# A change to a kernel

A Trainium2 kernel in raw Bass. Each change is traced through the code before it is run; then its result is given, and at the end why.

## The inputs

From the reference program:

~~~python
kernel_name = 'mk_gnn_preln_d1_gnn_r8_e717e5'
_drawn_inputs = setup_inputs
def setup_inputs(seed: int=0):
    np.random.seed(seed)
    _w = jnp.asarray
    def _rec_inputs():
        import jax
        import jax.numpy as jnp
        _gk = jax.random.key(seed)
        x = -0.0003713 + 1 * jax.random.normal(jax.random.fold_in(_gk, 1), (6250, 128), jnp.float32)
        _s = jax.random.randint(jax.random.fold_in(_gk, 2), (100000,), 0, 6250, jnp.int32)
        _d = jax.random.randint(jax.random.fold_in(_gk, 3), (100000,), 0, 6250, jnp.int32)
        _loop = jnp.arange(6250, dtype=jnp.int32)
        src = jnp.concatenate([_s, _d, _loop])
        dst = jnp.concatenate([_d, _s, _loop])
        _o = jnp.argsort(dst, stable=True)
        src = src[_o]
        dst = dst[_o]
        edge_attr_64 = 0.000155561 + 1.00019 * jax.random.normal(jax.random.fold_in(_gk, 11), (206250, 64), jnp.float32)
        return (x, src, dst, edge_attr_64)
    x, src, dst, edge_attr_64 = _rec_inputs()
    def _L0_gnn_setup():
        import jax, jax.numpy as jnp
        import numpy as np
        N, E, D, ED = (12500, 75000, 128, 64)
        RMS_EPS = 1.1920929e-07
        DEG_POWER = 0.5
        key = jax.random.key(seed)
        ks = jax.random.split(key, 12)
        s = 0.05
        return {'x': jax.random.normal(ks[0], (N, D), jnp.float32), 'edge_index': jax.random.randint(ks[1], (2, E), 0, N, jnp.int32), 'edge_attr': jax.random.normal(ks[2], (E, ED), jnp.float32), 'W1n': jax.random.normal(ks[3], (D, D), jnp.float32) * s, 'b1n': jnp.zeros((D,), jnp.float32), 'W2n': jax.random.normal(ks[4], (D, D), jnp.float32) * s, 'b2n': jnp.zeros((D,), jnp.float32), 'W1e': jax.random.normal(ks[5], (ED, D), jnp.float32) * s, 'b1e': jnp.zeros((D,), jnp.float32), 'W2e': jax.random.normal(ks[6], (D, D), jnp.float32) * s, 'b2e': jnp.zeros((D,), jnp.float32), 'gin_eps': jnp.float32(0.0), 'rms_w': jnp.ones((D,), jnp.float32)}
    _L0_gnn_all = _L0_gnn_setup()
    _L0_gnn_in = {k: v for k, v in _L0_gnn_all.items() if k in ('W1n', 'b1n', 'W2n', 'b2n', 'W1e', 'b1e', 'W2e', 'b2e', 'gin_eps', 'rms_w')}
    del _L0_gnn_all
    return {'x': x, 'src': src, 'dst': dst, 'edge_attr_64': edge_attr_64, 'L0_gnn_W1n': _L0_gnn_in['W1n'], 'L0_gnn_b1n': _L0_gnn_in['b1n'], 'L0_gnn_W2n': _L0_gnn_in['W2n'], 'L0_gnn_b2n': _L0_gnn_in['b2n'], 'L0_gnn_W1e': _L0_gnn_in['W1e'], 'L0_gnn_b1e': _L0_gnn_in['b1e'], 'L0_gnn_W2e': _L0_gnn_in['W2e'], 'L0_gnn_b2e': _L0_gnn_in['b2e'], 'L0_gnn_gin_eps': _L0_gnn_in['gin_eps'], 'L0_gnn_rms_w': _L0_gnn_in['rms_w']}
def setup_inputs(seed=0):
    import zlib
    import numpy as np
    out = dict(_drawn_inputs(seed))
    spreads = {'L0_gnn_b1n': (0.0, 1.396),
     'L0_gnn_b2n': (0.0, 0.606),
     'L0_gnn_b1e': (0.0, 2.0),
     'L0_gnn_b2e': (0.0, 2.0),
     'L0_gnn_rms_w': (1.0, 0.2)}
    factors = {'edge_attr_64': 8.0, 'L0_gnn_W1e': 8.0, 'L0_gnn_W2e': 3.995}
    for name, (base, spread) in spreads.items():
        noise = np.random.default_rng([zlib.crc32(name.encode()), seed]).standard_normal(out[name].shape)
        drawn = base * np.exp(spread * noise) if base else spread * noise
        out[name] = jnp.asarray(drawn.astype(out[name].dtype))
    for name, factor in factors.items():
        out[name] = (out[name] * factor).astype(out[name].dtype)
    return out
~~~

## The kernel

This version passes the check below. Parts that the changes do not touch are left out, as marked.

~~~python
import concourse.bass as bass
from concourse import mybir
from contextlib import ExitStack
F32 = mybir.dt.float32
F16 = mybir.dt.float16
BF16 = mybir.dt.bfloat16
I32 = mybir.dt.int32
I16 = mybir.dt.int16
ALU = mybir.AluOpType
ACT = mybir.ActivationFunctionType
AX = mybir.AxisListType
N, E, D, ED = 6250, 206250, 128, 64
NB = 128
NBLK = -(-N // NB)
# ... lines 15 to 35 stand in the diff
LOW_RUNS = [-(-256 * (LOOKS[p + 1] - LOOKS[p]) // (2 * LOW_ROWS)) * 2 for p in range(NPH)]
# ... lines 37 to 64 stand in the diff
XW = ROW + D
SLICE = 7
DVE_SLICES = 2
J = 2 * S
assert J * DT == S * TS and DC <= 128
DIV, SHIFT = 2675, 17
assert all(n * DIV >> SHIFT == n // NBLK and n * DIV < 2 ** 24 for n in range(NB * NBLK))
ACCW = N + 2 * WIN
ROWP = -(-S * LOW_STEP // 128)
MASKED = -4096.0
# ... lines 75 to 80 stand in the diff
    ctx = ExitStack()
    with ctx:
        def sb(name, shape, dt=F32):
            return ctx.enter_context(nc.sbuf_tensor(name, shape, dt))
        def sem(name, scope=ctx):
            return scope.enter_context(nc.semaphore(name))
        table = nc.dram_tensor("node_rows", (NP, ROW), F32).ap()
        s_kp = nc.dram_tensor("s_kp", (1, NBLK, NB), F32).ap()
        low_src = nc.dram_tensor("low_src", (128, ROWP), F16).ap()
        acc = sb("acc", [128, ACCW])
        t_words = sb("t_words", [128, NBLK * D])
        rel_s = sb("rel_s", [128, S, TS], I16)
        rel_d = sb("rel_d", [128, S, TD])
        lo_h = sb("lo_h", [128, S, TD], F16)
        iota_l = sb("iota_l", [128, 128, LB], F16)
        hi_f = sb("hi_f", [128, S, TD])
        code = sb("code", [128, S, TD])
        s_parts = sb("s_parts", [128, LK], F16)
        off = sb("off", [128, 3, S])
        base_f = sb("base_f", [1, 2 * S])
        base_i = sb("base_i", [1, 2 * S], I32)
        npass_i = sb("npass_i", [1, 2], I32)
# ... lines 103 to 108 stand in the diff
        w1n = sb("w1n", [D, D])
        w2n = sb("w2n", [D, D])
# ... lines 111 to 114 left out
        eps1 = sb("eps1", [128, 1])
        bias_split = sb("bias_split", [128, 2, 4 * D], BF16)
# ... lines 117 to 123 stand in the diff
        iota_h = sb("iota_h", [128, NBLK])
        idx = sb("idx", [128, S, TG], I32)
        part_f = sb("part_f", [128, 1])
        win_pos = sb("win_pos", [128, 2])
        ones = sb("ones", [128, 128])
        stat = sb("stat", [128, 6, NBLK])
# ... lines 130 to 135 left out
        extreme = sb("extreme", [128, 8])
        outside = sb("outside", [128, 8], BF16)
        arena = sb("arena", [128, 30100])
        bank2 = [ctx.enter_context(nc.psum_tensor(f"bank{2 * i}_{2 * i + 1}", [128, 1024], F32)) for i in range(4)]
        bank = [bank2[i // 2][:, i % 2 * 512:i % 2 * 512 + 512] for i in range(8)]
        T16 = t_words[:, :].bitcast(F16).rearrange("p (k f) -> p k f", k=NBLK)
# ... lines 142 to 180 left out
        halves = [(0, 4 * SLICE), (4 * SLICE, NBLK)]
        def per_node(ap, p0=0, p1=128):
# ... lines 183 to 191 stand in the diff
        loop.idx = idx
        loop.edge_rows = take(2, TG, XW).rearrange("p (u t w) -> p u t w", u=2, t=TG)
        attr_words = take(2 * TS // 2 * 128)
        loop.attr = attr_words.rearrange("p (u q e) -> p u q e", u=2, q=TS // 2)
        loop.early_s = attr_words[:, 0:EARLY * NB].rearrange("p (k n) -> p k n", n=NB)
        loop.early_rows = attr_words[:, EARLY * NB:EARLY * (NB + ROW)].rearrange("p (k d) -> p k d", d=ROW)
        epilogue_from = o[0]
# ... lines 199 to 205 stand in the diff
        loop.low_oh = take(2 * LB * 128 // 2).bitcast(F16).rearrange("p (u n t) -> p u n t", u=2, t=LB)
        loop.match_d = take(GW * TD // 2).bitcast(F16).rearrange("p (w t) -> p w t", t=TD)
        loop.match_g = take(GW * TG // 2).bitcast(F16).rearrange("p (w t) -> p w t", t=TG)
        loop.sel_d = take(TD, GW).rearrange("p (t w) -> p t w", t=TD)
        loop.sel_g = take(TG, GW).rearrange("p (t w) -> p t w", t=TG)
        loop.s_d = take(2, TD).rearrange("p (u t) -> p u t", u=2)
        loop.place = take(3, WIN).rearrange("p (a n) -> p a n", a=3)
        loop.sum_g = take(2 * D)
        loop.sum_d = take(D)
        loop.sum_x = take(D)
        loop.turned = take(2 * WIN)
        loop.picked = take(4 * NBLK)
# ... lines 218 to 225 left out
        def begin_sync(sp):
            sp.dma_start(dst_e.bitcast(I32), t["dst_e"]).then_inc(dst_in, 16)
            sp.dma_start(heads.bitcast(I32), t["heads"].broadcast_to((128, S * TS))).then_inc(heads_in, 16)
            sp.dma_start(head_off.bitcast(I32), t["head_off"]).then_inc(edge_in, 16)
            sp.dma_start(base_b.bitcast(I32), t["base"].broadcast_to((128, 2 * S))).then_inc(edge_in, 16)
# ... lines 231 to 266 left out
        def begin_scalar(act):
# ... lines 268 to 271 left out
            for j, (k0, k1) in enumerate(slices):
                if k0 >= halves[1][0]:
                    act.wait_ge(x_in[j], 16)
                    for k in range(k0, k1):
                        ins = nc.scalar.activation(rows[:, k, 1:ROW], x_sb[:, k, :], ACT.Copy, accum_out=stat[:, 0, k:k + 1])
            ins.then_inc(summed_x, 1)
            act.wait_ge(mean_ready, 1)
            for k in range(*halves[1]):
                ins = nc.scalar.activation(rows[:, k, 1:ROW], x_sb[:, k, :], ACT.Square, bias=stat[:, 1, k:k + 1],
                                           accum_out=stat[:, 2, k:k + 1])
            ins.then_inc(summed_sq, 1)
# ... lines 283 to 287 left out
            for j, (k0, k1) in enumerate(slices):
                for k in range(k0, k1):
                    ins = nc.scalar.activation(rows[:, k, 1:ROW], x_sb[:, k, :], ACT.Relu, bias=stat[:, 4, k:k + 1],
                                               scale=stat[:, 3, k:k + 1])
                ins.then_inc(normed, 1)
# ... lines 293 to 297 left out
            nc.scalar.activation(s_rows[0:NBLK, :], bank[3][0:NBLK, 0:NB], ACT.Copy).then_inc(s_kept, 1)
            act.wait_ge(scale_s, 1)
            for k in range(slices[DVE_SLICES][0], NBLK):
                nc.scalar.activation(scaled_rows[:, k, :], rows[:, k, 1:ROW], ACT.Copy, scale=stat[:, 0, k:k + 1]).then_inc(scaled_late, 1)
            for j, (k0, k1) in enumerate(slices):
# ... lines 303 to 307 left out
                if k1 * D > 2 * S * TS:
                    act.wait_ge(low_src_out, 16)
                nc.scalar.activation(T16[:, k0:k1, 0:D], scaled_rows[:, k0:k1, :], ACT.Copy).then_inc(high_part, 1)
        def begin_gpsimd(pool):
            def numbers(out, pattern, channel=0):
                nc.gpsimd.iota(out, pattern=pattern, base=0, channel_multiplier=channel,
# ... lines 314 to 320 stand in the diff
            numbers(iota_h[:, :], [[1, NBLK]])
            numbers(iota_c[:, :], [[1, CW]])
            numbers(iota_l[:, :, :], [[1, 128], [0, LB]])
            left = E - 1 - 128 * (TILES - 1)
            for out, ready in ((steps_of(rel, TS), rel_ready), (rel_s, rel_s_ready)):
                pool.wait_ge(ready, 1)
                nc.gpsimd.memset(out[:, S - SHORT:S, TS - 1:TS], MASKED).then_inc(masked, 1)
# ... lines 328 to 330 left out
                if ready is rel_ready:
                    pool.wait_ge(based, 1)
                    nc.gpsimd.memset(acc[:, :], 0.0).then_inc(acc_clear, 1)
# ... lines 334 to 336 left out
            pool.wait_ge(scaled_late, 2 * SLICE)
            pool.wait_ge(stored, 16)
# ... lines 339 to 347 stand in the diff
                pe.wait_ge(oh_ready, p + 1)
                for j in range(J):
                    mm = nc.tensor.matmul(bank[5][0:DC, j:j + 1], tile_oh[:, j, :, :].rearrange("p w t -> p (w t)"), ones_bf[:, 0:1],
                                          start=True, stop=True)
                mm.then_inc(counted, 1)
                pe.wait_ge(spread_ready, p + 1)
                for j in range(J):
                    mm = nc.tensor.matmul(bank[7][:, 0:NBLK], low_of[0:DC, :, j], high_of[0:DC, :, j], start=False, stop=j == J - 1,
                                          skip_group_check=True)
                mm.then_inc(placed, 1)
            pe.wait_ge(zeros_ready, 1)
            nc.tensor.matmul(bank[7][:, 0:NBLK], zeros_bf[:, :], zeros_bf[:, 0:NBLK], start=True, stop=True).then_inc(placed, 1)
# ... lines 360 to 364 left out
            nc.tensor.transpose(bank[3][0:NBLK, 0:NB], stat[:, 1, :], ident[:, :]).then_inc(s_turned, 1)
            pe.wait_ge(split_in, 16 * 12)
            pe.wait_ge(dve_done, 1)
        def begin_vector(v):
            n, n_roots = [0], [0]
            def step(ins):
                n[0] += 1
                ins.then_inc(dve, 1)
                v.wait_ge(dve, n[0])
            nc.vector.memset(ones_bf[:, :], 1.0)
            nc.vector.memset(outside[:, :], 0.0)
# ... lines 376 to 384 stand in the diff
            nc.vector.tensor_copy(tile_pos[:, :], pos_i[:, 1:2])
            nc.vector.tensor_copy(win_pos[:, 1:2], pos_i[:, 2:3])
            step(nc.vector.tensor_copy(stat[:, 5, 4:5], pos_i[:, 0:1]))
            nc.vector.scalar_tensor_tensor(out=win_pos[:, 0:1], in0=stat[:, 5, 4:5], scalar=-float(W), in1=part_f[:, :],
                                           op0=ALU.mult, op1=ALU.add)
# ... lines 390 to 402 left out
            nc.vector.tensor_tensor(off[:, 0:2, :], off_v[:, 0:2, :], base_v[:, 0:1, :].broadcast_to((128, 2, S)), ALU.subtract)
            step(nc.vector.tensor_tensor(off[:, 2, :], off_v[:, 2, :], base_v[:, 1, :], ALU.subtract))
            flat_o = off[:, :, :].rearrange("p a s -> p (a s)")
# ... lines 406 to 416 stand in the diff
                    ins = nc.vector.bn_stats(bn[:, k, :], x_sb[:, k, :])
                step(ins)
# ... lines 419 to 451 left out
            def offsets():
                inverse_root(stat[:, 3, :], stat[:, 2, :], stat[:, 0, :])
                nc.vector.tensor_tensor(stat[:, 4, :], stat[:, 1, :], stat[:, 3, :], ALU.mult).then_inc(scale_ready, 1)
            def inverse_root(root, of, a):
# ... lines 456 to 460 left out
                step(nc.vector.tensor_scalar(a, a, -0.5, 1.5, ALU.mult, ALU.add))
# ... lines 462 to 464 left out
            late = slice(*halves[1])
            v.wait_ge(summed_x, 1)
# ... lines 467 to 473 stand in the diff
            nc.vector.scalar_tensor_tensor(out=rel, in0=heads, scalar=penalty[:, 0:1], in1=rel, op0=ALU.mult,
                                           op1=ALU.add).then_inc(rel_ready, 1)
            nc.vector.tensor_scalar(nid_f[:, :], head_off[:, 3 * S:5 * S], fast[:, 0:1], tile_pos[:, 0:1], ALU.mult, ALU.add)
            v.wait_ge(masked, MASKS // 2)
            nc.vector.tensor_scalar(rel_d[:, :, :], steps_of(rel, TS)[:, :, 0:TD], MID, None, ALU.add).then_inc(npass_ready, 1)
            def degree_pass(p):
                m = [0]
                def pass_step(ins):
                    m[0] += 1
                    ins.then_inc(deg_step, 1)
# ... lines 484 to 487 left out
                for w in range(W):
                    ins = nc.vector.tensor_scalar(tile_oh[:, :, w, :], rel_t, float(w) - MID, None, ALU.is_equal)
                ins.then_inc(oh_ready, 1)
# ... lines 491 to 502 left out
                nc.vector.tensor_tensor(high_of[0:DC, :, :], high_of[0:DC, :, :],
                                        nid_h[0:DC, 2, :].unsqueeze(1).broadcast_to((DC, NBLK, J)), ALU.mult).then_inc(spread_ready, 1)
# ... lines 505 to 528 left out
            for (out, _), (a, h) in zip(by_group(rel_flat, heads), by_group(dst_e, heads)):
                ins = nc.vector.tensor_tensor(out, a, h, ALU.subtract)
# ... lines 531 to 571 left out
        begin_gpsimd(nc.gpsimd)
        begin_tensor(nc.tensor)
        begin_vector(nc.vector)
# ... lines 575 to 581 stand in the diff
             squared, ms_ready, rms_ready, inverse, normed, y_ready, stored) = split_sems(
                "h_turned weighted combined hidden_ps hidden_ready mlp_ps out_ready "
                "squared_out ms_ready rms_ready inverse normed_out y_ready stored_out", st)
            G = 4
            GROUPS = -(-NBLK // G)
            CHUNK = 2
# ... lines 588 to 603 left out
            def live(e):
                return 0 <= e < GROUPS
# ... lines 606 to 616 left out
            def _(pe):
                def turn_rows(e):
# ... lines 619 to 623 left out
                    for g in range(n):
                        mm = nc.tensor.transpose(hT_b[u][:, g, :], row(e * G + g), ident[:, :])
# ... lines 626 to 632 left out
                def mlp(e):
# ... lines 634 to 638 left out
                    for g in range(n):
                        mm = nc.tensor.matmul(mlp_b[u][:, g, :], hidT[:, u, g, :], w2n[:, :], start=False, stop=g == n - 1)
# ... lines 641 to 649 left out
            def _(act):
# ... lines 651 to 656 left out
                def square(e):
                    act.wait_ge(out_ready, e + 1)
                    for g in range(blocks(e)):
                        ins = nc.scalar.activation(squares[:, e % 2, g, :], row(e * G + g), ACT.Square,
                                                   accum_out=norm[:, 0, e % 4, g:g + 1])
                    ins.then_inc(squared, 1)
                def root(e):
                    here = norm[:, 1, e % 4, 0:blocks(e)]
# ... lines 665 to 674 left out
            def _(v):
# ... lines 676 to 681 left out
                def finish(e):
# ... lines 683 to 686 left out
                    for g in range(n):
                        out = row(e * G + g)
                        ins = nc.vector.scalar_tensor_tensor(out=out, in0=out, scalar=norm[:, 2, e % 4, g:g + 1], in1=rmsw_b[:, :],
# ... lines 690 to 732 left out
            def _(sp):
                def load(q):
                    here = slice(q * CHUNK * G, min(NBLK, (q + 1) * CHUNK * G))
                    sp.dma_start(s_b[:, here, :], s_kp[:, here, :].broadcast_to((128, here.stop - here.start, NB))).then_inc(s_in[q], 16)
                    sp.dma_start(rows_of(here.start, here.stop), per_node(table)[:, here, :]).then_inc(rows_in[q], 16)
                def load_x(q):
                    here = slice(q * CHUNK * G, min(NBLK, (q + 1) * CHUNK * G))
# ... lines 740 to 746 left out
                for e in range(GROUPS):
# ... lines 748 to 750 left out
                    if e * G < PREST:
                        p, k0, k1 = OUT_PARTS[-1][1], e * G, min(PREST, e * G + G)
                        sp.dma_start(t["out"][p * NBLK + k0:p * NBLK + k1, :].unsqueeze(0), x_sb[p:p + 1, k0:k1, :]).then_inc(stored, 16)
# ... lines 754 to 756 left out
def clear(nc, sems):
    nc.all_engine_barrier()
    engines = [nc.sync, nc.scalar, nc.vector, nc.gpsimd, nc.tensor]
    for i, s in enumerate(sems):
# ... lines 761 to 767 left out
def units(k):
    return (UNITS_D + UNITS_G)[k][1]
def pairs_of(p):
    first = sum(units(k) for k in range(PHASES[p][0])) // 2
# ... lines 772 to 777 stand in the diff
    for c in range(-1, S + 2):
        one(c, c % 2)
def encode(nc, part, code, hi_f, rel_d, inside, step):
    if part == 0:
        nc.vector.tensor_scalar(inside, rel_d[:, :, :], 0.0, None, ALU.is_ge)
        step(nc.vector.scalar_tensor_tensor(out=code[:, :, :], in0=hi_f[:, :, :], scalar=float(W), in1=rel_d[:, :, :],
                                            op0=ALU.mult, op1=ALU.add))
    if part == 1:
        step(nc.vector.scalar_tensor_tensor(out=inside, in0=rel_d[:, :, :], scalar=float(W), in1=inside, op0=ALU.is_lt, op1=ALU.mult))
    if part == 2:
        step(nc.vector.scalar_tensor_tensor(out=code[:, :, :], in0=code[:, :, :], scalar=1.0, in1=inside, op0=ALU.add, op1=ALU.mult))
    if part == 3:
        step(nc.vector.tensor_scalar(code[:, :, :], code[:, :, :], -1.0, None, ALU.add))
def column(c):
    return c if isinstance(c, int) else bass.ds(c, 1)
def load_numbers(sp, t, loop, loaded):
    sp.dma_start(loop.idx.rearrange("p s t -> p (s t)"), t["src_g"]).then_inc(loaded, 16)
def low_of_step(low_src, c):
    run = low_src.rearrange("p r -> (p r)")[c * LOW_STEP:(c + 1) * LOW_STEP]
    return run.unsqueeze(0).broadcast_to((128, LOW_STEP))
# ... lines 798 to 804 stand in the diff
    sel_d, sel_g, s_d, idx, place = loop.sel_d, loop.sel_g, loop.s_d, loop.idx, loop.place
    match_d, match_g = loop.match_d, loop.match_g
    sum_g, sum_d, sum_x, turned = loop.sum_g, loop.sum_d, loop.sum_x, loop.turned
    with ExitStack() as st:
# ... lines 809 to 814 left out
        codes_ready = known("codes_ready")
# ... lines 816 to 830 left out
        tile_ps = known("tile_ps")
        strip_ready = known("strip_ready")
        x_ps = known("x_ps")
        x_ready = known("x_ready")
# ... lines 835 to 843 left out
        pair_bank = bank2[2]
# ... lines 845 to 848 left out
        def pass_sync(sp):
            def one(c, u):
# ... lines 851 to 862 left out
                sp.dma_start(low_b[:, u, :], low_of_step(low_src, c)).then_inc(low_in[u], 16)
# ... lines 864 to 868 left out
            sp.dma_start(loop.early_s, s_kp[:, 0:EARLY, :].broadcast_to((128, EARLY, NB))).then_inc(early_in, 16)
            sp.dma_start(loop.early_rows, table.rearrange("(p k) d -> p k d", k=NBLK)[:, 0:EARLY, :]).then_inc(early_in, 16)
# ... lines 871 to 874 left out
        def pass_gpsimd(pool):
            def one(c, u):
                if not live(c):
                    return
                for i in range(UG):
                    if not (isinstance(c, int) and c < 2):
                        pool.wait_ge(summed_g, (c - 2) * UG + (i + 1))
# ... lines 882 to 891 stand in the diff
            steps(pool, one)
            for u in range(2):
# ... lines 894 to 896 left out
        def pass_tensor(pe):
            def edge_mlp(c, u, p):
# ... lines 899 to 907 left out
                for j, pair in enumerate(pairs):
                    for odd in range(2):
                        rowsof = slice(odd * ED, odd * ED + ED)
                        at = odd * 512 + j * D
                        mm = nc.tensor.matmul(z_bank[:, at:at + D], attr[rowsof, u, pair, :], w1e[rowsof, :],
                                              start=False, stop=j == len(pairs) - 1)
                mm.then_inc(z_ps, 1)
            def look(c, p):
                first, last = LOOKS[p], LOOKS[p + 1]
# ... lines 917 to 919 left out
                for k in range(first, last):
                    for j in range(2):
                        nth = 2 * (k - first) + j
                        at = nth * NBLK
                        for part in range(2):
                            mm = nc.tensor.matmul(look_ps[:, at:at + NBLK], low_t[:, (c * NPH + p) % RL, nth * 128:(nth + 1) * 128],
                                                  s_parts[:, part * NBLK:(part + 1) * NBLK], start=part == 0, stop=part == 1)
                mm.then_inc(looked, 1)
            def sum_dense(c, k):
                pe.wait_ge(sel_d_ready, c * UD + (k + 1))
                pe.wait_ge(r_ready, c * U + (k + 1))
                if k == 0 and not (isinstance(c, int) and c < 1):
                    pe.wait_ge(sum_d_ready, c)
                    pe.wait_ge(sum_g_ready, c)
# ... lines 934 to 940 stand in the diff
                pe.wait_ge(r_ready, c * U + (UD + i + 1))
                if i == 0:
                    pe.wait_ge(sum_d_ready, c + 1)
                first, n = UNITS_G[i]
                for g in range(n):
                    mm = nc.tensor.matmul(sum_g_ps[g * GW:(g + 1) * GW, :], sel_g[:, first + g, :], edge_rows[:, u, first + g, 1:XW],
                                          start=i == 0, stop=i == UG - 1, tile_position=(0, g * GW))
                mm.then_inc(summed_g, 1)
            def count_pair(c, u, p):
                pe.wait_ge(pair_ready, c * NA + (p + 1))
# ... lines 951 to 957 stand in the diff
                    pe.wait_ge(strip_ready, 2 * (c * NA + NA))
                    if not (isinstance(c, int) and c < 1):
                        pe.wait_ge(x_ready, c * 2)
                for k in range(k0, k1):
                    mm = nc.tensor.matmul(x_sum[0:XC, 0:2 * D], strip[:, u, k, :], T16[:, k, :],
                                          start=k == 0, stop=k == NBLK - 1)
                if k1 == NBLK:
                    mm.then_inc(x_ps, 1)
# ... lines 966 to 974 left out
            def window_gathered(c):
                pe.wait_ge(turned_ready, c + 1)
                nc.tensor.matmul(win_g, w2e[:, :], turned[:, WIN:2 * WIN], start=True, stop=False)
                nc.tensor.matmul(win_g, sum_g[:, 0:D], place[:, 2, :], start=False, stop=True).then_inc(win_g_ps, 1)
            def window_dense(c):
                pe.wait_ge(x_ready, c * 2 + 2)
                nc.tensor.matmul(win_d, w2e[:, :], turned[:, 0:WIN], start=True, stop=False)
                nc.tensor.matmul(win_d, sum_x[0:XC, :], place[0:XC, 0, :], start=False, stop=True).then_inc(win_d_ps, 1)
            def one(c, u):
                for p in range(NPH):
                    last = p == NPH - 1
# ... lines 986 to 988 left out
                        for i in range(UG):
                            sum_gathered(c - 1, 1 - u, i)
# ... lines 991 to 997 stand in the diff
                    if c == S and p == 0:
                        spread_rows(c - 1, 1 - u, 0, NBLK)
                    elif c < S and live(c - 1) and SPREAD_AT[p] < SPREAD_AT[p + 1]:
                        spread_rows(c - 1, 1 - u, SPREAD_AT[p], SPREAD_AT[p + 1])
# ... lines 1002 to 1011 left out
        def pass_scalar(act):
            def relu(c, u, k):
# ... lines 1014 to 1016 left out
                if k < UD:
                    first, n = UNITS_D[k]
                    if not (isinstance(c, int) and c < 1):
                        act.wait_ge(summed_d, (c - 1) * UD + (k + 1))
                    out = r_d[:, first:first + n, :]
                else:
                    first, n = UNITS_G[k - UD]
                    if not (isinstance(c, int) and c < 2):
                        act.wait_ge(summed_g, (c - 2) * UG + (k - UD + 1))
# ... lines 1026 to 1029 left out
            def keep_counts(c, u, p):
                for j in range(2):
                    act.wait_ge(tile_ps, 2 * (c * NA + p) + (j + 1))
                    if p == 0 and j == 0 and not (isinstance(c, int) and c < 2):
                        act.wait_ge(x_ps, c - 1)
                    tile = 2 * p + j
                    nc.scalar.activation(strip[:, u, :, tile * W:tile * W + W],
                                         pair_bank[:, j * 512:j * 512 + CW].rearrange("p (k w) -> p k w", w=W), ACT.Copy).then_inc(strip_ready, 1)
            def one(c, u):
# ... lines 1039 to 1045 left out
                if live(c - 1):
                    act.wait_ge(summed_d, c * UD)
# ... lines 1048 to 1050 left out
                for p in range(NPH):
# ... lines 1052 to 1056 left out
                    if live(c):
                        if p > 0:
                            keep_counts(c, u, 2 * p)
# ... lines 1060 to 1066 stand in the diff
                if p == 0 and c >= 2:
                    v.wait_ge(low_in[u], (c - u) * 8)
# ... lines 1069 to 1071 left out
                nc.vector.tensor_scalar(low_t[:, (c * NPH + p) % RL, 0:LOW_ROWS * run].rearrange("p (a r) -> p a r", a=LOW_ROWS),
                                        low_b[:, u, LOW_AT[p]:LOW_AT[p + 1]].rearrange("p (a r) -> p a r", a=LOW_ROWS)[:, :, 0:run],
                                        part_f[:, 0:1], None, ALU.is_equal).then_inc(low_t_ready, 1)
            def pair(c, u, p):
                if c * NA + p >= PB:
                    v.wait_ge(tile_ps, 2 * (c * NA + p - PB + 1))
                if 2 * p % LB == 0:
# ... lines 1079 to 1088 stand in the diff
                here = rel_s[:, column(c), first:first + n]
                return nc.vector.tensor_tensor(to, here.unsqueeze(1).broadcast_to((128, GW, n)), iota_r[:, :, 0:n], ALU.is_equal)
            def pick_s(c, u, k):
                v.wait_ge(looked, look_of(c * UL + k))
                for j in range(2):
                    at_slot, at = slice(2 * k + j, 2 * k + j + 1), (2 * (k % 2) + j) * NBLK
                    ins = nc.vector.scalar_tensor_tensor(
                        out=loop.picked[:, at:at + NBLK], in0=iota_h[:, :], scalar=hi_f[:, column(c), at_slot],
                        in1=look_ps[:, at:at + NBLK], op0=ALU.is_equal, op1=ALU.mult, accum_out=s_d[:, u, at_slot])
                ins.then_inc(s_ready, 1)
            def match_dense(c):
                match(match_d[:, :, :], c, 0, TD).then_inc(equal_d, 1)
            def scale_dense(c, u, j):
                first, n = UNITS_D[j]
                here = slice(first, first + n)
                v.wait_ge(s_ready, c * UL + UL)
                v.wait_ge(equal_d, c + 1)
                if not (isinstance(c, int) and c < 1):
                    v.wait_ge(summed_d, (c - 1) * UD + (j + 1))
                nc.vector.tensor_tensor(sel_d[:, here, :], match_d[:, :, here].rearrange("p w t -> p t w"),
                                        s_d[:, u, here].unsqueeze(2).broadcast_to((128, n, GW)), ALU.mult).then_inc(sel_d_ready, 1)
            def match_gathered(c):
                match(match_g[:, :, :], c, TD, TG).then_inc(equal_g, 1)
            def scale_gathered(c, u, i):
                first, n = UNITS_G[i]
                here = slice(first, first + n)
# ... lines 1115 to 1118 left out
                nc.vector.tensor_tensor(sel_g[:, here, :], match_g[:, :, here].rearrange("p w t -> p t w"),
                                        edge_rows[:, u, here, 0:1].broadcast_to((128, n, GW)), ALU.mult).then_inc(sel_g_ready, 1)
# ... lines 1121 to 1123 left out
            def add_windows(c):
# ... lines 1125 to 1128 left out
                nc.vector.tensor_tensor(acc[:, bass.ds(base_g, WIN)], acc[:, bass.ds(base_g, WIN)], win_g, ALU.add).then_inc(added, 1)
                v.wait_ge(added, c * 2 + 1)
                nc.vector.tensor_tensor(acc[:, bass.ds(base_d, WIN)], acc[:, bass.ds(base_d, WIN)], win_d, ALU.add).then_inc(added, 1)
            def keep_x(c):
# ... lines 1133 to 1139 stand in the diff
            def places(c):
# ... lines 1141 to 1147 stand in the diff
                n[0] += 1
                ins.then_inc(codes_ready, 1)
                v.wait_ge(codes_ready, n[0])
# ... lines 1151 to 1153 left out
            def one(c, u):
                for p in range(NPH):
                    last = p == NPH - 1
# ... lines 1157 to 1162 left out
                    if live(c + 1) and not last:
                        turn_low(c + 1, 1 - u, p + 1)
                    if live(c + 2) and last:
                        turn_low(c + 2, u, 0)
                    if live(c - 1) and p == 0:
# ... lines 1168 to 1174 stand in the diff
                    if live(c) and p == 1:
                        match_dense(c)
# ... lines 1177 to 1205 left out
def kernel(**inputs):
# ... lines 1207 to 1229 left out
    dense = src[tile_of_slot[:, :TD]]
# ... lines 1231 to 1258 left out
~~~

## The check

Each version is built for the chip and then run in the instruction-level simulator with its race detector on. The run must end, and the outputs must be finite and agree with the reference within bounds. A version can fail by a data race, a semaphore race, a deadlock, NaN or inf, wrong values, a read of memory that it has not written, or a refusal by the build. The simulator fills memory that was never written with NaN and refuses most reads of bytes that still belong to an earlier tile.

## Change 1, to the kernel above

~~~diff
--- before.py
+++ after.py
@@ -15,21 +15,21 @@
 NP = 128 * NBLK
 OUT_PARTS = [(0, 112), (112, N // NBLK)]
 PREST = N - N // NBLK * NBLK
-WIN = 128
-TD, TG = 18, 16
+WIN = 96
+TD, TG = 20, 16
 TS = TD + TG
-LOOKS = [0, 2, 4, 6, 8, 9]
-UNITS_D = [(0, 4), (4, 4), (8, 4), (12, 4), (16, 2)]
+LOOKS = [0, 2, 4, 6, 8, 10]
+UNITS_D = [(0, 4), (4, 4), (8, 4), (12, 4), (16, 4)]
 UNITS_G = [(0, 4), (4, 4), (8, 4), (12, 4)]
 UD, UG = len(UNITS_D), len(UNITS_G)
 U = UD + UG
 PHASES = [(0, 1), (2, 3), (4, 5), (6, 7), (8,)]
 NPH = len(PHASES)
-SPREAD_AT = [0, 8, 10, 24, 38, 49]
+SPREAD_AT = [0, 10, 12, 27, 42, 49]
 UL = TD // 2
 RL = 2
 PB = 3
-GROUP_AT = [0, 5, 10, 14]
+GROUP_AT = [0, 5, 10, 15]
 GROUP_G = [0, 4, 8, 12]
 TILES = -(-E // 128)
 LOW_ROWS, LOW_GAP = 3, 2
@@ -37,28 +37,28 @@
 LOW_AT = [sum(LOW_ROWS * (run + LOW_GAP) for run in LOW_RUNS[:p]) for p in range(NPH + 1)]
 LOW_STEP = LOW_AT[NPH]
 LOW_OUT = LOW_ROWS * max(LOW_RUNS)
-S = -(-TILES // (TS - 1)) - 1
+S = -(-TILES // TS)
 SHORT = S * TS - TILES
 assert 0 < SHORT <= S
 FIRST_TILE = [c * TS - max(0, c - (S - SHORT)) for c in range(S + 1)]
-SLOTS_D = [(g, i) for i in range(4) for g in range(4)] + [(0, 4), (1, 4)]
+SLOTS_D = [(g, i) for i in range(5) for g in range(4)]
 SLOTS_G = [(g, i) for i in range(4) for g in range(4)]
 TILE_D, TILE_G = [GROUP_AT[g] + i for g, i in SLOTS_D], [TD + GROUP_G[g] + i for g, i in SLOTS_G]
 assert TILE_G[-1] == TS - 1
 LAST_SLOT = (TILE_D + TILE_G).index(TS - 2)
 AP = 3
-ATTR_PAIRS = [0, 8, 15, 17]
+ATTR_PAIRS = [0, 8, 16, 18]
 ATTR_PHASES = [0, 2, 4, 5]
-W = 7
+W = 6
 DT = TS // 2
 DC = DT * W
 GW = 32
 CW = NBLK * W
-WS = W + 1
+WS = 8
 XC = TD * W
 NPASS = -(-N // W)
 NA = TD // 2
-LB = 6
+LB = 10
 LK = 2 * NBLK
 SCALE_S = 2.0 ** 15
 ROW = 1 + D
@@ -75,6 +75,7 @@
 EARLY = 16
 MID = (W - 1) / 2
 MASKS = 4
+CHECKS = 6
 EPS_LN = 1e-5
 EPS_RMS = 1.1920929e-07
 def build(nc, t):
@@ -103,6 +104,7 @@
         npass_f = sb("npass_f", [128, 1])
         fast = sb("fast", [128, 1])
         penalty = sb("penalty", [128, 1])
+        drop = sb("drop", [128, 1])
         x_scale = sb("x_scale", [128, 2])
         w1e = sb("w1e", [2 * ED, D])
         w2e = sb("w2e", [D, D])
@@ -117,7 +119,7 @@
         ones_bf = sb("ones_bf", [128, 128], BF16)
         zeros_bf = sb("zeros_bf", [1, 128], BF16)
         ident = sb("ident", [128, 128])
-        iota = sb("iota", [128, WIN])
+        iota = sb("iota", [128, 128])
         iota_s = sb("iota_s", [128, GW])
         iota_r = sb("iota_r", [128, GW, TD], F16)
         iota_c = sb("iota_c", [128, CW], F16)
@@ -183,9 +185,8 @@
             return ap[p0 * NBLK:p1 * NBLK, :].rearrange("(p k) d -> p k d", k=NBLK)
         def by_group(a, of_heads):
             a, h = steps_of(a, TS), steps_of(of_heads, TS)
-            dense, rest = a[:, :, 0:16].rearrange("p s (i g) -> p s i g", g=4), a[:, :, TD:TS].rearrange("p s (i g) -> p s i g", g=4)
-            return [(dense, h[:, :, 0:4].unsqueeze(2).broadcast_to((128, S, 4, 4))),
-                    (a[:, :, 16:TD], h[:, :, 0:2]),
+            dense, rest = a[:, :, 0:TD].rearrange("p s (i g) -> p s i g", g=4), a[:, :, TD:TS].rearrange("p s (i g) -> p s i g", g=4)
+            return [(dense, h[:, :, 0:4].unsqueeze(2).broadcast_to((128, S, 5, 4))),
                     (rest, h[:, :, TD:TD + 4].unsqueeze(2).broadcast_to((128, S, 4, 4)))]
         o[0] = 0
         loop = LoopBuffers()
@@ -199,7 +200,7 @@
         loop.r_d = take(TD, D).rearrange("p (t d) -> p t d", t=TD)
         strip_words = take(2 * NBLK * XC // 2)
         loop.strip = strip_words.bitcast(F16).rearrange("p (u k c) -> p u k c", u=2, k=NBLK)
-        loop.scratch = strip_words[:, 0:S * TD].rearrange("p (s t) -> p s t", s=S)
+        loop.scratch = strip_words[:, S % 2 * (NBLK * XC // 2):S % 2 * (NBLK * XC // 2) + S * TD].rearrange("p (s t) -> p s t", s=S)
         loop.low_b = take(2 * LOW_STEP // 2).bitcast(F16).rearrange("p (u e) -> p u e", u=2)
         loop.low_t = take(RL * LOW_OUT // 2).bitcast(F16).rearrange("p (r e) -> p r e", r=RL)
         loop.code_oh = take(PB * 2 * NBLK * WS // 2).bitcast(F16).rearrange("p (u t k w) -> p u t k w", u=PB, t=2, w=WS)
@@ -314,7 +315,7 @@
                                allow_small_or_imprecise_dtypes=True).then_inc(consts, 1)
             numbers(part_f[:, :], [[0, 1]], 1)
             nc.gpsimd.memset(ones[:, :], 1.0).then_inc(consts, 1)
-            numbers(iota[:, :], [[1, WIN]])
+            numbers(iota[:, :], [[1, 128]])
             pool.wait_ge(consts, 3)
             nc.gpsimd.affine_select(out=ident[:, :], in_=ones[:, :], compare_op=ALU.is_equal, fill=0.0, base=0,
                                     pattern=[[-1, 128]], channel_multiplier=1).then_inc(consts, 1)
@@ -339,9 +340,9 @@
         def begin_tensor(pe):
             pe.wait_ge(consts, 4)
             pe.wait_ge(found, 1)
-            for j in range(5):
-                mm = nc.tensor.matmul(bank[4][:, 0:1], ones_bf[:, :], outside[:, j:j + 1], start=j == 0, stop=j == 4)
-            mm.then_inc(total_ready, 1)
+            for j in range(CHECKS):
+                nc.tensor.matmul(bank[4][:, 0:1], ones_bf[:, :], outside[:, j:j + 1], start=j == 0, stop=j == CHECKS - 1)
+            nc.tensor.matmul(bank[5][:, 0:1], ones_bf[:, :], outside[:, CHECKS:CHECKS + 1], start=True, stop=True).then_inc(total_ready, 1)
             pe.wait_ge(w_in, 16 * 9)
             nc.tensor.matmul(bank[6][:, 0:1], w1n[:, :], b2e_col[:, :], start=True, stop=True).then_inc(b1n_ps, 1)
             def degree_pass(p):
@@ -376,9 +377,9 @@
             nc.vector.memset(zeros_bf[:, :], 0.0).then_inc(zeros_ready, 1)
             v.wait_ge(consts, 1)
             pos_i = stat[:, 5, 0:4].bitcast(I32)
-            nc.vector.tensor_scalar(stat[:, 5, 4:5], part_f[:, :], 9363.0, None, ALU.mult)
+            nc.vector.tensor_scalar(stat[:, 5, 4:5], part_f[:, :], float(-(-65536 // W)), None, ALU.mult)
             nc.vector.tensor_copy(pos_i[:, 2:3], part_f[:, :])
-            step(nc.vector.tensor_scalar(stat[:, 5, 5:6], part_f[:, :], 3856.0, None, ALU.mult))
+            step(nc.vector.tensor_scalar(stat[:, 5, 5:6], part_f[:, :], float(-(-65536 // DT)), None, ALU.mult))
             step(nc.vector.tensor_copy(pos_i[:, 0:2], stat[:, 5, 4:6]))
             nc.vector.tensor_scalar(pos_i[:, 2:3], pos_i[:, 2:3], GW - 1, None, ALU.bitwise_and)
             step(nc.vector.tensor_scalar(pos_i[:, 0:2], pos_i[:, 0:2], 16, None, ALU.arith_shift_right))
@@ -406,11 +407,13 @@
             nc.vector.tensor_reduce(extreme[:, 1:2], in_group, AX.X, ALU.min)
             nc.vector.tensor_reduce(extreme[:, 4:5], in_group, AX.X, ALU.max)
             nc.vector.tensor_reduce(extreme[:, 2:3], flat_o, AX.X, ALU.min)
-            step(nc.vector.tensor_reduce(extreme[:, 3:4], flat_o, AX.X, ALU.max))
-            for j, (limit, op) in enumerate(((W / 2, ALU.is_gt), (0.0, ALU.is_lt), (0.0, ALU.is_lt),
-                                             (float(WIN - GW + 1), ALU.is_ge), (float(GW - W), ALU.is_gt))):
-                ins = nc.vector.tensor_scalar(outside[:, j:j + 1], extreme[:, j:j + 1], limit, None, op)
-            ins.then_inc(found, 1)
+            nc.vector.tensor_reduce(extreme[:, 5:6], off[:, 0, :], AX.X, ALU.max)
+            step(nc.vector.tensor_reduce(extreme[:, 3:4], off[:, 1:3, :].rearrange("p a s -> p (a s)"), AX.X, ALU.max))
+            for j, (limit, op) in enumerate(((2 * W - 0.5 - MID, ALU.is_gt), (0.0, ALU.is_lt), (0.0, ALU.is_lt),
+                                             (float(WIN - GW), ALU.is_gt), (float(GW - 2 * W), ALU.is_gt),
+                                             (float(WIN - W), ALU.is_gt))):
+                nc.vector.tensor_scalar(outside[:, j:j + 1], extreme[:, j:j + 1], limit, None, op)
+            nc.vector.tensor_scalar(outside[:, CHECKS:CHECKS + 1], extreme[:, 0:1], W / 2, None, ALU.is_gt).then_inc(found, 1)
             def statistics(j):
                 v.wait_ge(x_in[j], 16)
                 for k in range(*slices[j]):
@@ -467,7 +470,10 @@
             nc.vector.tensor_scalar(stat[:, 1, late], stat[:, 0, late], -1.0 / D, None, ALU.mult).then_inc(mean_ready, 1)
             v.wait_ge(total_ready, 1)
             step(nc.vector.tensor_scalar(fast[:, :], bank[4][:, 0:1], 0.0, None, ALU.is_equal))
-            step(nc.vector.tensor_scalar(npass_f[:, :], fast[:, :], float(1 - NPASS), float(NPASS), ALU.mult, ALU.add))
+            step(nc.vector.tensor_scalar(npass_f[:, :], bank[5][:, 0:1], 0.0, float(NPASS - 2), ALU.is_equal, ALU.add))
+            step(nc.vector.tensor_tensor(npass_f[:, :], npass_f[:, :], fast[:, :], ALU.mult))
+            step(nc.vector.tensor_scalar(npass_f[:, :], npass_f[:, :], -1.0, float(NPASS), ALU.mult, ALU.add))
+            nc.vector.tensor_scalar(drop[:, :], fast[:, :], MASKED, -float(W), ALU.mult, ALU.add)
             step(nc.vector.tensor_scalar(penalty[:, :], fast[:, :], -1.0, 1.0, ALU.mult, ALU.add))
             nc.vector.tensor_copy(npass_i[:, 0:1], npass_f[0:1, :])
             step(nc.vector.tensor_copy(npass_i[:, 1:2], npass_f[0:1, :]))
@@ -575,7 +581,7 @@
         nc.scalar.wait_ge(npass_ready, 1)
         n_pass = nc.values_load(npass_i[0:1, 1:2], min_val=1, max_val=NPASS)
         with nc.Fori(0, n_pass) as _:
-            edge_pass(nc, t, loop, table, s_kp, low_src, T16, acc, rel_s, rel_d, lo_h, iota_l, hi_f, code, s_parts, off, base_f, base_i,
+            edge_pass(nc, t, loop, table, s_kp, low_src, T16, acc, rel_s, rel_d, lo_h, iota_l, hi_f, code, s_parts, off, drop, base_f, base_i,
                       x_scale, w1e, w2e, bias_split, ones_bf, iota, iota_r, iota_c, iota_h, part_f, bank, bank2)
         with ExitStack() as st:
             (h_turned, weighted, combined, hidden_ps, hidden_ready, mlp_ps, out_ready,
@@ -772,6 +778,8 @@
     return range(first, first + sum(units(k) for k in PHASES[p]) // 2)
 def look_of(pair):
     return pair // UL * NPH + pair % UL // 2 + 1
+def low_set(c, p):
+    return (c * (TD // LB) + 2 * p // LB) % 2
 def live(c):
     return not isinstance(c, int) or 0 <= c < S
 def steps(eng, one):
@@ -798,7 +806,7 @@
 def load_low(sp, loop, low_src, loaded):
     for c in range(2):
         sp.dma_start(loop.low_b[:, c, :], low_of_step(low_src, c)).then_inc(loaded, 16)
-def edge_pass(nc, t, loop, table, s_kp, low_src, T16, acc, rel_s, rel_d, lo_h, iota_l, hi_f, code, s_parts, off, base_f, base_i,
+def edge_pass(nc, t, loop, table, s_kp, low_src, T16, acc, rel_s, rel_d, lo_h, iota_l, hi_f, code, s_parts, off, drop, base_f, base_i,
               x_scale, w1e, w2e, bias_split, ones_bf, iota, iota_r, iota_c, iota_h, part_f, bank, bank2):
     edge_rows, attr, r_d, strip = loop.edge_rows, loop.attr, loop.r_d, loop.strip
     low_b, low_t, code_oh, low_oh = loop.low_b, loop.low_t, loop.code_oh, loop.low_oh
@@ -882,10 +890,11 @@
                         pool.sem_inc(slot_free, 1)
                     for j in fetched(c, i):
                         if c > 0:
+                            after = (c - 1) * NA + j // 2 * NA // (TG // 2)
                             if j % 2:
-                                pool.wait_ge(tile_ps, 2 * ((c - 1) * NA + (j // 2 + 6)))
+                                pool.wait_ge(tile_ps, 2 * (after + 6))
                             else:
-                                pool.wait_ge(strip_ready, 2 * ((c - 1) * NA + (j // 2 + 5)))
+                                pool.wait_ge(strip_ready, 2 * (after + 5))
                         nc.gpsimd.indirect_dma_start(
                             out=edge_rows[:, u, j, 0:ROW], out_offset=None, in_=table,
                             in_offset=bass.IndirectOffsetOnAxis(ap=idx[:, c, j:j + 1], axis=0)).then_inc(gathered[u][i], 16)
@@ -934,7 +943,7 @@
                 first, n = UNITS_D[k]
                 for g in range(n):
                     mm = nc.tensor.matmul(sum_d_ps[g * GW:(g + 1) * GW, :], sel_d[:, first + g, :], r_d[:, first + g, :],
-                                          start=k == 0, stop=k == UD - 1 - g // 2, tile_position=(0, g * GW))
+                                          start=k == 0, stop=k == UD - 1, tile_position=(0, g * GW))
                 mm.then_inc(summed_d, 1)
             def sum_gathered(c, u, i):
                 pe.wait_ge(sel_g_ready, c * UG + (i + 1))
@@ -951,7 +960,7 @@
                 for j in range(2):
                     if not (isinstance(c, int) and c * NA + p < 1):
                         pe.wait_ge(strip_ready, 2 * (c * NA + p - 1) + (j + 1))
-                    nc.tensor.matmul(pair_bank[:, j * 512:j * 512 + CW], low_oh[:, (u + 2 * p // LB) % 2, :, 2 * p % LB + j], code_oh[:, p % PB, j, :, 0:W],
+                    nc.tensor.matmul(pair_bank[:, j * 512:j * 512 + CW], low_oh[:, low_set(c, p), :, 2 * p % LB + j], code_oh[:, (c * NA + p) % PB, j, :, 0:W],
                                      start=True, stop=True).then_inc(tile_ps, 1)
             def spread_rows(c, u, k0, k1):
                 if k0 == 0:
@@ -991,7 +1000,7 @@
                     if live(c) and last:
                         for k in range(UD):
                             sum_dense(c, k)
-                    if live(c) and not last:
+                    if live(c):
                         count_pair(c, u, 2 * p + 1)
                     if live(c + 1):
                         look(c + 1, p)
@@ -1060,7 +1069,7 @@
                         relu(c, u, 2 * p)
                         if p < NPH - 1:
                             relu(c, u, 2 * p + 1)
-                            keep_counts(c, u, 2 * p + 1)
+                        keep_counts(c, u, 2 * p + 1)
             steps(act, one)
         def pass_vector(v):
             def turn_low(c, u, p):
@@ -1079,10 +1088,10 @@
                     here = lo_h[:, column(c), 2 * p:2 * p + LB]
                     if not isinstance(c, int):
                         here = here.rearrange("p o t -> p (o t)")
-                    nc.vector.tensor_tensor(low_oh[:, (u + 2 * p // LB) % 2, :, :], here.unsqueeze(1).broadcast_to((128, 128, LB)),
+                    nc.vector.tensor_tensor(low_oh[:, low_set(c, p), :, :], here.unsqueeze(1).broadcast_to((128, 128, LB)),
                                             iota_l[:, :, :], ALU.is_equal)
                 for j in range(2):
-                    ins = nc.vector.tensor_scalar(code_oh[:, p % PB, j, :, 0:W], iota_c[:, :].rearrange("p (k w) -> p k w", w=W), code[:, column(c), 2 * p + j:2 * p + j + 1],
+                    ins = nc.vector.tensor_scalar(code_oh[:, (c * NA + p) % PB, j, :, 0:W], iota_c[:, :].rearrange("p (k w) -> p k w", w=W), code[:, column(c), 2 * p + j:2 * p + j + 1],
                                                   None, ALU.is_equal)
                 ins.then_inc(pair_ready, 1)
             def match(to, c, first, n):
@@ -1133,7 +1142,7 @@
                 v.wait_ge(x_ps, c + 1)
                 if not (isinstance(c, int) and c < 1):
                     v.wait_ge(win_d_ps, c)
-                nc.vector.tensor_scalar(place[:, 0, :], iota[:, :], off[:, 0, column(c)].unsqueeze(1) if isinstance(c, int)
+                nc.vector.tensor_scalar(place[:, 0, :], iota[:, 0:WIN], off[:, 0, column(c)].unsqueeze(1) if isinstance(c, int)
                                         else off[:, 0, column(c)], x_scale[:, 1:2], ALU.is_equal, ALU.mult).then_inc(x_ready, 1)
                 nc.vector.tensor_reduce(sum_x[0:XC, :], x_sum[0:XC, 0:2 * D].rearrange("p (a d) -> p d a", a=2), AX.X,
                                         ALU.add).then_inc(x_ready, 1)
@@ -1141,7 +1150,7 @@
                 if not (isinstance(c, int) and c < 1):
                     v.wait_ge(win_g_ps, c)
                 for a, scale in ((1, 1.0 / SCALE_S), (2, 1.0)):
-                    nc.vector.tensor_scalar(place[:, a, :], iota[:, :], off[:, a, column(c)].unsqueeze(1) if isinstance(c, int)
+                    nc.vector.tensor_scalar(place[:, a, :], iota[:, 0:WIN], off[:, a, column(c)].unsqueeze(1) if isinstance(c, int)
                                             else off[:, a, column(c)], scale, ALU.is_equal, ALU.mult).then_inc(place_ready, 1)
             n = [0]
             def step(ins):
@@ -1168,7 +1177,7 @@
                         scale_gathered(c - 1, 1 - u, 2)
                         scale_gathered(c - 1, 1 - u, 3)
                     if c == S and p == 0:
-                        nc.vector.tensor_scalar(rel_s[:, :, :], rel_s[:, :, :], float(-W), None, ALU.add)
+                        nc.vector.tensor_scalar(rel_s[:, :, :], rel_s[:, :, :], drop[:, 0:1], None, ALU.add)
                         step(nc.vector.tensor_scalar(rel_d[:, :, :], rel_d[:, :, :], float(-W), None, ALU.add))
                         for part in range(4):
                             encode(nc, part, code, hi_f, rel_d, loop.scratch, step)
~~~

### Trace

1. Hunks in diff order.
 - Constants: `WIN` 128→96, `TD` 18→20, `W` 7→6, `LB` 6→10, plus `LOOKS`, `UNITS_D`, `SPREAD_AT`, `GROUP_AT`, `S`, `SLOTS_D`, `ATTR_PAIRS`, `WS`.
 - New `CHECKS`, new buffer `drop`, `iota` fixed at 128 columns.
 - `by_group` has two views; `loop.scratch` moves to half `S % 2` of the strip.
 - The pre-pass tests: `outside` columns 0 to 6, `extreme` column 5, banks 4 and 5, `npass_f`.
 - `low_set`, the `code_oh` slot, and the gather waits on `tile_ps` and `strip_ready`.
 - `sum_dense` stop; the tenth `count_pair` and `keep_counts`; `iota[:, 0:WIN]`; `rel_s` reduced by `drop`.

2. Constants by hand. `TILES` = 1612 and `TS` = 36, so `S` = 45 and `SHORT` = 1620 - 1612 = 8, which satisfies `0 < SHORT <= S`. `J` = 90 and `DT` = 18: 90·18 = 1620 = 45·36, and `DC` = 108. `CW` = 294 fits 512 columns, and `XC` = 120 fits 128 partitions. `TILE_D` covers 0 to 19; `TILE_G[-1]` = 20+12+3 = 35 = `TS - 1`. `LAST_SLOT` finds tile 34, group 3, i=2. The asserts hold.

3. Do the attribute chunks still match the phases? Units are now all four tiles. Phases 0-1 take 16 tiles (8 pairs), 2-3 the next 8 pairs, phase 4 two more: 8, 16, 18, as `ATTR_PAIRS` says. `LOW_RUNS` is 172 in every phase; two pairs need 512 columns and `LOW_ROWS * run` is 516. `LOW_STEP` is 5·522 = 2610.

4. Arena space in words: edge_rows 8224, attr 4608, r_d 2560, strip 5880, low_b 2610, low_t 516, code_oh 1176, low_oh 1280, match_d 320, match_g 256, sel_d 640, sel_g 512, s_d 40, place 288, sums 512, turned 192, picked 196. The total is 29810 of 30100. `early_rows` ends at 16·257 = 4112, inside 4608. Outside the arena growth is about 1 KB per partition, mostly `iota_l` (+1024 bytes), offset by `acc` (-256) and `idx` (-192). The whole total cannot be formed from the printed lines.

5. Scratch. Is the half free? The last step is 44, u = 0, and `spread_rows(c - 1, 1 - u, 0, NBLK)` at c = 45 reads half 0. `S % 2` is 1, so scratch starts at word 2940 and takes 900 words, inside half 1, last used by step 43. With even `S` the old address was the free half; with odd `S` it would have collided, so the move is needed and correct.

6. Low one-hots. `low_set(c, p)` is (2c + 2p//10) % 2: set 0 for p 0-4, set 1 for p 5-9. Rewriting set 1 at p=5 of step c follows `v.wait_ge(tile_ps, 2 * (c * NA + p - PB + 1))`, that is pairs through 10c+2; its last reader was pair 10c-1. At p=0 pairs through 10c-3 are done and the last reader was 10c-5. Both close.

7. `code_oh` slot. `NA` = 10 is no longer a multiple of 3, so slot `p % PB` would give step c+1's pair 0 the slot of pair 9. Both writer and reader now use `(c * NA + p) % PB`, and the wait covers the pair three earlier. `steps` runs Python integers, so the index is a constant.

8. The tenth pair. PE issues `count_pair(c,u,9)` after `sum_dense`; it needs `strip_ready` of pair 8 and `pair_ready` 10c+10. ACT does `keep_counts(8)`, `relu(8)`, `keep_counts(9)`; relu 8 needs only z of phase 4 and sums of step c-2. The dense sums need relus 0 to 4, done by phase 2. PE then reaches `spread_rows` of the next step, waiting `strip_ready` 2·(10c+10), which ACT meets without anything PE still owes. No cycle appears. The vector side's calls of `pair` and `pick_s` stand in left-out lines; whether they reach index 9 is not shown.

9. Gather waits. j=15 gives `after` = 10(c-1)+8, so `tile_ps` 2·(10c+4); j=14 gives `strip_ready` 2·(10c+3). These are pairs in the middle of step c. Sums over step c's gathered rows are issued during step c+1, and the step-c pairs need no gather of step c. For c=44 the values are 888 and 886 of 900. They are reached.

10. PSUM for `sum_dense`: every unit has four slots, one per group, so each column tile starts at k=0 and stops at k=4. The old per-group stop was for the short unit.

11. Pre-pass. `outside` has 8 columns, columns 0 to 6 are written, and the last write carries `found`; PE waits `found` before reading. Extreme columns 0 to 5 are filled by the stepped last reduce and the reduces before it. The bank 5 write precedes `total_ready`, and the DVE read is in a `step` that waits for completion. PE next writes bank 5 only after `oh_ready`, which DVE raises later. Meanwhile PE may write bank 6, another bank, so the collision rule of the Trainium skill's PSUM page is met. One PSUM input per instruction is legal.

12. Pass count. Bank 5 zero gives NPASS-1, times fast 1, negated plus NPASS: 1. Nonzero gives 2. Fast 0 gives NPASS. In a second fast pass `drop` = -4102 puts every `rel_s` out of the 32-wide match, since the first pass already summed those rows; only `rel_d`, moved by -W, adds the x counts for offsets 6 to 11. Int16 holds -8198. The limit 12 - 0.5 - 2.5 = 9 admits centred rel up to 8.5, which is 11 uncentred. Coverage is right. `drop` is written before stepped instructions on its own engine and read far later.

13. Do the inputs stay fast? Average degree is 33, so a tile spans about 4 to 6 nodes. Group heads reach 4·128/33 ≈ 16, limit 20. Group 3 starts near 1920/33 ≈ 58 with spread about 1.3, limit 64. Dense tile 19 starts near 74, limit 90. If the tested offsets already contain the position in the group, 64 would be exceeded; the former limit of 96 with `WIN` 128 shows they do not. Partitions 120 to 127 are part of the reduce over `off[:, 0, :]`; their slot (p//6 = 20 or 21) is filled by left-out host lines. Slot 21 unclipped would be near 93, above 90, and would force the slow path. That stays open.

14. Divisions: 10923·p >> 16 gives p//6 and 3641·p >> 16 gives p//18 for p < 128. Both old constants follow from the same formula with 7 and 17. The 16-bit shifts have no rounding slip.

15. Window. `place` takes `iota[:, 0:WIN]`, width 96, and `turned` has 2·96. Offset plus position stays at or below 64+31 = 95. `acc` keeps N+2·96 columns.

16. Weighing. No printed line fails. The riskiest access is the scratch in strip half 1 at c = 45, closed by `S % 2 * (NBLK * XC // 2)` against a last reader on half 0; next is the rotating `code_oh` slot, closed by the matching index. What remains is unseen: the vector calls for pair 9 and the padding rows of `head_off`. The forecast is a pass.

Verdict before the run: it passes the check (chance of passing: 77 in 100).

### Result

The version passed the check. It also gave the right result on a Trainium2 chip.

## Why change 1 passed

A near version failed with a data race:

~~~text
RaceCondition: Single-core race (core 0)
WRITE(arena) without proper synchronization with prior op READ(arena) which is PE instruction #8981, but this WRITE is only synchronized with PE instructions through #8978.
Prior Instruction I-20090 :  PE Matmult wait:S[x_ready]>=88 out=[dt.float32@bank2_3_set+512:[[1024, 120], [1, 256]]] in=[dt.float16@t_words_set:[[12544, 128], [1, 256]], dt.float16@arena_set+30784:[[60200, 128], [1, 120]]] start_tensor_calc=True stop_tensor_calc=False tile_size=(128, 128) tile_position=(0, 0) 
[cut]
~~~

From that version to this one:

~~~diff
--- before.py
+++ after.py
@@ -201,5 +201,5 @@
         strip_words = take(2 * NBLK * XC // 2)
         loop.strip = strip_words.bitcast(F16).rearrange("p (u k c) -> p u k c", u=2, k=NBLK)
-        loop.scratch = strip_words[:, 0:S * TD].rearrange("p (s t) -> p s t", s=S)
+        loop.scratch = strip_words[:, S % 2 * (NBLK * XC // 2):S % 2 * (NBLK * XC // 2) + S * TD].rearrange("p (s t) -> p s t", s=S)
         loop.low_b = take(2 * LOW_STEP // 2).bitcast(F16).rearrange("p (u e) -> p u e", u=2)
         loop.low_t = take(RL * LOW_OUT // 2).bitcast(F16).rearrange("p (r e) -> p r e", r=RL)
~~~

The easiest place to break was the re-encode that runs after the last step. The kernel before the change had `S` = 48, an even count; the new constants give ceil(1612/36) = 45, an odd one. At c = 45 the tensor engine issues `spread_rows(c - 1, 1 - u, 0, NBLK)` with 1 - u = 0, so it reads strip half 0. In the same phase the vector engine runs `encode(nc, part, code, hi_f, rel_d, loop.scratch, step)`.

The near version kept scratch at `strip_words[:, 0:S * TD]`, inside half 0. Its message names a Matmult that waits `x_ready` >= 88 = 2·44 and reads arena at fp16 element 30784. That is word 15392, where the strip starts: the first matmul of step 44's spread. The writer is named only as WRITE(arena); the one line that differs moves only `loop.scratch`, so the write goes through that view, as the encode's does at c = 45.

The passing version starts scratch at `S % 2 * (NBLK * XC // 2)` = 2940. Its 900 words fit half 1, last used by step 43, and `keep_x` for step 43 waits `x_ps` >= 44. With 48 steps the last one used half 1, so offset 0 was the free half.

The rule, from the code and the message: scratch must sit in the half that the last step does not use, unless the encode waits for the last step's spread.

The trace in hindsight. Step 5 decided it: parity of `S`, the last spread on half 0, scratch on half 1. Step 6 is false at "the last reader was 10c-5": set 0 serves pairs 0 to 4, so the reader is 10(c-1)+4 = 10c-6, and the wait still covers it. Step 5's order after step 43 rests on the call to `keep_x`, which is left out. Step 8 leaned on left-out calls of `pair` and `pick_s`; the pass settles that the tenth pair is fed. Step 13 rested on left-out host lines; the pass does not tell which pass count ran.

To carry over. When a change alters the step count of a double-buffered loop, recompute which half the last step uses, and check that any scratch overlaid on that buffer lies in the other half and is written after a wait for the reads of the step before the last, or is written only after a wait for the last step's reads.
